# A change to a kernel

A Trainium2 kernel in raw Bass. Each change is traced through the code before it is run; then its result is given, and at the end why.

## The inputs

From the reference program:

~~~python
kernel_name = 'mk_flamingo_gated_d2_seqx_r8_99fe43'
~~~

The reference program's inputs, by name, type and shape:

~~~text
x: float32 [4, 512, 128]
ctx_1024: float32 [4, 77, 128]
g_xattn: float32 [2]
g_ffn: float32 [2]
L0_xattn_Wq: float32 [128, 128]
L0_xattn_bq: float32 [128]
L0_xattn_Wkv: float32 [128, 256]
L0_xattn_bkv: float32 [256]
L0_xattn_Wp: float32 [128, 128]
L0_xattn_bp: float32 [128]
L0_ffn_router_W: float32 [128, 8]
L0_ffn_router_b: float32 [8]
L0_ffn_ln_g: float32 [8, 128]
L0_ffn_ln_b: float32 [8, 128]
L0_ffn_W1: float32 [8, 128, 512]
L0_ffn_b1: float32 [8, 512]
L0_ffn_W2: float32 [8, 512, 128]
L0_ffn_b2: float32 [8, 128]
L1_xattn_wq: float32 [128, 128]
L1_xattn_bq: float32 [128]
L1_xattn_wk: float32 [128, 128]
L1_xattn_bk: float32 [128]
L1_xattn_wv: float32 [128, 128]
L1_xattn_bv: float32 [128]
L1_xattn_wo: float32 [128, 128]
L1_xattn_bo: float32 [128]
L1_ffn_gate_w: float32 [8, 128]
L1_ffn_correction_bias: float32 [8]
L1_ffn_Wg: float32 [8, 128, 64]
L1_ffn_Wu: float32 [8, 128, 64]
L1_ffn_Wd: float32 [8, 64, 128]
L1_ffn_Wg_s: float32 [128, 64]
L1_ffn_Wu_s: float32 [128, 64]
L1_ffn_Wd_s: float32 [64, 128]
~~~

## The kernel

This version passes the check below. Parts that the changes do not touch are left out, as marked.

~~~python
import concourse.bass as bass
from concourse import mybir
from contextlib import ExitStack
F32 = mybir.dt.float32
F32R = mybir.dt.float32r
I32 = mybir.dt.int32
# ... lines 7 to 12 stand in the diff
Q = T * P
L = 2
S = 77
HD = 8
G = 4
HG = 4
H = G * HG
GW = HG * HD
KG = HG * S
C = -(-KG // P)
E = 8
FF = 512
FC = FF // P
I1 = 64
PAIRS = E // 2
# ... lines 28 to 34 left out
W1_AT, W2_AT, B1_AT, B2_AT = 0, FF, 2 * FF, 2 * FF + FC
WW = B2_AT + P
R_BK, R_BQ, R_BV, R_B1, R_LNG, R_LNB, R_GW = 0, 8, 16, 18, 50, 58, 66
ROWS = 74
CH = [(c * P) % S for c in range(C)]
def build(nc, I, out):
    ctx = ExitStack()
    with ctx:
        def sb(name, shape, dt=F32):
            return ctx.enter_context(nc.sbuf_tensor(name, shape, dt))
        def sem(name):
            return ctx.enter_context(nc.semaphore(name))
        X = sb("X", [P, B * T, P])
# ... lines 48 to 50 left out
        cols = sb("cols", [P, ROWS])
# ... lines 52 to 57 left out
        wpx = sb("wpx", [P, L, P])
        wkS = sb("wkS", [P, L, G, P])
        wqS = sb("wqS", [P, L, G, P])
# ... lines 61 to 65 left out
        rb = sb("rb", [P, E])
        cb = sb("cb", [P, E])
        rw = sb("rw", [P, E])
        w12 = sb("w12", [P, E, WW])
        wcur = sb("wcur", [P, 4, WW])
        wg1 = sb("wg1", [P, PAIRS + 1, P])
        wu1 = sb("wu1", [P, PAIRS + 1, P])
        wd1 = sb("wd1", [P, PAIRS + 1, P])
# ... lines 74 to 78 left out
        pickr = sb("pickr", [P, PAIRS, P], F32R)
# ... lines 80 to 83 left out
        Z = sb("Z", [P, 2, G, Q], F32R)
        qhi = sb("qhi", [P, G, Q], F32R)
        khi = qhi[:, :, 0:B * S]
        xT = sb("xT", [P, Q])
# ... lines 88 to 90 left out
        oT = sb("oT", [P, Q])
        st6w = sb("st6w", [P, 3 * T, 6])
        mv = sb("mv", [P, 3 * T, 2])
        ve = sb("ve", [P, 3 * T])
# ... lines 95 to 101 stand in the diff
        cmpa = sb("cmpa", [P, T, E, E])
# ... lines 103 to 106 left out
        t4 = sb("t4", [P, T])
        e2 = sb("e2", [P, T])
        ex = sb("ex", [P, T, E])
# ... lines 110 to 112 left out
        before = sb("before", [P, T + 1, E])
# ... lines 114 to 140 left out
        flatPr = Pr[:, :, :, :].rearrange("p s g q -> p (s g q)")
# ... lines 142 to 144 left out
        hid = flatPr[:, 10 * P:(10 + 2 * FC) * P].rearrange("p (i c n) -> p i c n", i=2, c=FC)
        flatW = wcur[:, :, :].rearrange("p i w -> p (i w)")
# ... lines 147 to 159 stand in the diff
        x_in = [sem(f"x_in{b}") for b in range(B)]
        ctx_in, rows_in, attw_in, small_in, w1_in, w2_in, b2_in, m1w_in = (sem(n) for n in (
            "ctx_in", "rows_in", "attw_in", "small_in", "w1_in", "w2_in", "b2_in", "m1w_in"))
        zeroed = sem("zeroed")
        consts = sem("consts")
        setup_ps, setup_sb, setup_act = sem("setup_ps"), sem("setup_sb"), sem("setup_act")
        dstep, astep, pstep = sem("dstep"), sem("astep"), sem("pstep")
        xn_ready, xt_ps, xt_sb, v_ps, v_sb, q_ps, qh_sb, z_sb = (sem(n) for n in (
# ... lines 168 to 184 stand in the diff
            "n3_ready", "t3_ps", "t3_sb", "l3_ps", "l3_sb", "e3_sb", "c3_sb", "c3_ps", "c3h_sb", "c3l_sb"))
        g_ps, u_ps, c_ps, sg_sb, su_sb, h3_sb, y3_ps, x_out = (sem(n) for n in (
            "g_ps", "u_ps", "c_ps", "sg_sb", "su_sb", "h3_sb", "y3_ps", "x_out"))
        stored = sem("stored")
        LN = L * B
        block = ctx.enter_context(nc.Block())
        def tails(eng, experts, done):
            eng.wait_ge(table_sb, 1)
            for e in experts:
                row = eng.value_load(tailI[0:1, e:e + 1], min_val=0, max_val=E * R)
                eng.dma_start(xs_dram[bass.ds(row, P), :], zero[:, :]).then_inc(done, 16)
        @block.sync
        def _(sp):
# ... lines 198 to 200 left out
            sp.dma_start(ctx_sb[:, :, :], I["ctx_1024"].rearrange("b k d -> k b d")).then_inc(ctx_in, 16)
# ... lines 202 to 206 left out
            sp.dma_start(w12[:, :, B2_AT:B2_AT + P],
                         I["L0_ffn_b2"].rearrange("(o e) n -> o e n", o=1).broadcast_to([P, E, P])).then_inc(b2_in, 16)
            sp.wait_ge(zeroed, 4)
            for w, name in ((wg1, "L1_ffn_Wg"), (wu1, "L1_ffn_Wu")):
                sp.dma_start(w[:, 0:PAIRS, :].rearrange("p a (e i) -> p (a e) i", e=2),
                             I[name].rearrange("e d i -> d e i")).then_inc(m1w_in, 16)
                sp.dma_start(w[:, PAIRS, 0:I1], I[name + "_s"]).then_inc(m1w_in, 16)
            for two in range(2):
                sp.dma_start(wd1[I1 * two:I1 * (two + 1), 0:PAIRS, :],
                             I["L1_ffn_Wd"].rearrange("(a e) i n -> e i a n", e=2)[two]).then_inc(m1w_in, 16)
            sp.dma_start(wd1[0:I1, PAIRS, :], I["L1_ffn_Wd_s"]).then_inc(m1w_in, 16)
            sp.wait_ge(consts, 1)
            sp.dma_start(xs_dram[E * R:E * R + P, :], zero[:, :]).then_inc(idle_zero, 16)
            tails(sp, range(0, E, 2), tails_sp)
            def load_tile(i, ring):
# ... lines 222 to 228 stand in the diff
            def store_tile(i, ring):
                sp.wait_ge(yo_sb, i + 1)
                sp.dma_start(y_dram[bass.ds(i * P, P), :], yo[:, ring, :]).then_inc(y_st[ring], 16)
            for i in range(4):
                load_tile(i, i)
            with sp.Fori(1, NT // 4) as k:
                for u in range(4):
                    sp.wait_ge(t_ps, k * 4 + (u - 3))
                    load_tile(k * 4 + u, u)
                    store_tile(k * 4 + (u - 4), u)
            for i in range(NT // 4 * 4, NT):
                sp.wait_ge(t_ps, i - 3)
# ... lines 241 to 244 left out
            for b in range(B):
                sp.wait_ge(x_out, b + 1)
# ... lines 247 to 249 left out
        M1W = 16 * 7
        @block.gpsimd
        def _(pool):
            n = [0]
            def link(ins):
                n[0] += 1
                ins.then_inc(pstep, 1)
                pool.wait_ge(pstep, n[0])
# ... lines 258 to 293 left out
            link(pool.iota(tileI[:, :], pattern=[[1, NT]], base=0, channel_multiplier=0))
# ... lines 295 to 301 stand in the diff
            link(pool.memset(mpad[:, :, :], 0.0))
            link(pool.memset(gpad[:, :, :], 0.0))
            pool.tensor_copy(pickr[:, :, :], pick[:, :, :]).then_inc(consts, 1)
            def keys(s):
                l, b = divmod(s, B)
                pool.wait_ge(setup_sb, 3 + l)
                if s >= 2:
                    pool.wait_ge(s_ps, G * C * (s - 1))
                for g in range(G):
                    o = K4[:, s % 2, g, 0:KG].rearrange("p (h k) -> p h k", h=HG)
                    k = kst[:, l, g, S * b:S * (b + 1)]
                    pool.tensor_tensor(o, k.unsqueeze(1).broadcast_to([P, HG, S]),
                                       maskK[:, g, :].unsqueeze(2).broadcast_to([P, HG, S]),
                                       ALU.mult).then_inc(k4_ready, 1)
            def add_bias(s):
                l, b = divmod(s, B)
                if l == 0:
                    pool.wait_ge(setup_sb, 5)
# ... lines 320 to 352 stand in the diff
            def gather(b):
                for t in range(T):
                    for k, dst in enumerate((y1, y2)):
                        pool.indirect_dma_start(
                            out=dst[:, T * b + t, :], in_=y_dram, out_offset=None,
# ... lines 358 to 372 stand in the diff
            bkv = I["L0_xattn_bkv"].rearrange("(g h x) -> g h x", g=G, h=HG)
# ... lines 374 to 384 left out
            eng.dma_start(rows[R_LNG:R_LNG + E, :], I["L0_ffn_ln_g"]).then_inc(rows_in, 16)
            eng.dma_start(rows[R_LNB:R_LNB + E, :], I["L0_ffn_ln_b"]).then_inc(rows_in, 16)
            eng.dma_start(rows[R_GW:R_GW + E, :], I["L1_ffn_gate_w"]).then_inc(rows_in, 16)
# ... lines 388 to 396 left out
            eng.dma_start(rb[:, :], I["L0_ffn_router_b"].rearrange("(o n) -> o n", o=1).broadcast_to([P, E])).then_inc(small_in, 16)
            eng.dma_start(cb[:, :], I["L1_ffn_correction_bias"].rearrange("(o n) -> o n", o=1).broadcast_to([P, E])).then_inc(small_in, 16)
# ... lines 399 to 409 left out
            def x_copy(s):
                eng.wait_ge(xt_ps, s + 1)
                eng.activation(xT[:, :], ps[:, F, :], ACT.Copy).then_inc(xt_sb, 1)
            def q_upper(s, g):
                l = s // B
# ... lines 415 to 421 stand in the diff
                if s >= 2:
                    eng.wait_ge(s_ps, G * C * (s - 1))
                eng.activation(Z[3 * GW:3 * GW + H, s % 2, :, :],
                               ps[3 * GW:3 * GW + H, F, :].unsqueeze(1).broadcast_to([H, G, Q]),
                               ACT.Copy).then_inc(mz_sb, 1)
            def exps(s, c, g):
                i = G * C * s + G * c + g
                n = C * s + c
                eng.wait_ge(s_ps, i + 1)
                if n >= 2 and g == 0:
                    eng.wait_ge(pv_done, n - 1)
                eng.activation(Pr[:, n % 2, g, :], ps[:, S0 + i % 2, :], ACT.Exp, scale=SCALE).then_inc(p_sb, 1)
            def route_copy(b):
                eng.wait_ge(xa_ps, b + 1)
                eng.activation(xaT[:, :], ps[:, RB, :], ACT.Copy).then_inc(xa_sb, 1)
# ... lines 437 to 462 stand in the diff
                for g in range(G):
# ... lines 464 to 491 stand in the diff
            tails(eng, range(1, E, 2), tails_act)
# ... lines 493 to 503 left out
                    gelu(k * 4 + u, u % 2, u % 4)
# ... lines 505 to 514 stand in the diff
                return nc.tensor.matmul(o, w, x, start=start, stop=stop)
            pe.wait_ge(pstep, 2)
            pe.wait_ge(rows_in, 16 * 18)
            nc.tensor.transpose(ps[:, F, 0:ROWS], rows[:, :], ident[0:ROWS, 0:ROWS]).then_inc(setup_ps, 1)
# ... lines 519 to 537 left out
            def front_x(s):
                pe.wait_ge(xn_ready, s + 1)
                if s % B:
                    pe.wait_ge(mz_sb, s)
                for t in range(T):
                    ins = nc.tensor.transpose(ps[:, F, P * t:P * (t + 1)], xn[:, T * (s % B) + t, :], ident[:, :])
# ... lines 544 to 551 stand in the diff
                ins.then_inc(v_ps, 1)
            def front_q(s, g):
# ... lines 554 to 566 stand in the diff
                    if t == 0:
                        pe.wait_ge(k4_ready, G * s + g + 1)
                    if j < 3:
                        pe.wait_ge(z_sb, G * (s + 1))
                    else:
                        pe.wait_ge(mx_done, T * G * s + j - 2)
                    mm(ps[:, F + j % 3, 0:KG], Z[0:3 * GW, s % 2, g, P * t:P * (t + 1)],
                       K4[0:3 * GW, s % 2, g, 0:KG]).then_inc(mx_ps, 1)
            def front_m(s):
                pe.wait_ge(mx_done, T * G * (s + 1))
                for t in range(T):
                    ins = mm(ps[:, F, P * t:P * (t + 1)], mpad[:, t, :], ident[:, :])
                ins.then_inc(mt_ps, 1)
            def scores(s, c, g):
# ... lines 581 to 588 stand in the diff
            def pv(s, c):
                n = C * s + c
                pe.wait_ge(p_sb, G * (n + 1))
# ... lines 592 to 600 stand in the diff
                        ins = nc.tensor.matmul(ps[cols_g, bank, :], w[:, cols_g], Pr[:, n % 2, g, :],
                                               start=c == 0, stop=c == C - 1, tile_position=(0, GW * g))
                ins.then_inc(pv_done, 1)
            def w1_bias(s):
                pe.wait_ge(mx_done, T * G * min(s + 2, B))
                pe.wait_ge(w1_in, 16 * E)
                for e in (2 * s, 2 * s + 1):
                    for c in range(FC):
                        i = FC * (e % 2) + c
                        ins = mm(ps[:, F + 2, i:i + 1], w12[:, e, W1_AT + P * c:W1_AT + P * (c + 1)], cols[:, R_LNB + e:R_LNB + e + 1])
                ins.then_inc(b1_ps, 1)
# ... lines 612 to 618 stand in the diff
                    ins = nc.tensor.transpose(ps[:, bank, P * t:P * (t + 1)], src(t), ident[:, :])
                ins.then_inc(done, 1)
            def route_x(b):
# ... lines 622 to 625 left out
            def route_logits(b):
# ... lines 627 to 630 left out
            def route_places(b):
# ... lines 632 to 635 left out
            def mix_x(b):
                pe.wait_ge(n3_ready, b + 1)
                if b:
                    pe.wait_ge(c3l_sb, b)
                else:
                    pe.wait_ge(get_sb, 1)
                transposed(RB, lambda t: xn[:, T * b + t, :], t3_ps)
# ... lines 643 to 680 stand in the diff
                front_x(s0)
                front_v(s0)
                for g in range(G):
                    front_q(s0, g)
                for t in range(T):
# ... lines 686 to 729 stand in the diff
            route_places(B - 1)
            pe.wait_ge(row_sb, B)
            mm(ps[:, RB, 0:E], ones[:, :], before[:, T, :]).then_inc(count_ps, 1)
# ... lines 733 to 773 left out
            tile_out(i - 1, (i - 1) % 2, (i - 1) % 4)
# ... lines 775 to 784 stand in the diff
            def link(ins):
                n[0] += 1
                ins.then_inc(dstep, 1)
                dve.wait_ge(dstep, n[0])
# ... lines 789 to 805 left out
            def scaled(m, dst, src, at=0):
                for t in range(m):
                    ins = dve.tensor_scalar(dst(t), src(t), mv[:, t, 0:1], rs[:, at + t:at + t + 1], ALU.subtract, ALU.mult)
                return ins
# ... lines 810 to 876 left out
            def v_mask(s):
                dve.wait_ge(v_ps, s + 1)
                if s >= 2:
                    dve.wait_ge(pv_done, C * (s - 1))
                dve.tensor_tensor(V4[:, s % 2, :, :], ps[:, F + 1, 0:C * P].rearrange("p (c n) -> p c n", c=C),
                                  maskV[:, :, :], ALU.mult).then_inc(v_sb, 1)
            def z_rows(s, g):
                l = s // B
# ... lines 885 to 891 stand in the diff
            def maxima(s, t):
                for g in range(G):
                    j = G * t + g
                    dve.wait_ge(mx_ps, T * G * s + j + 1)
                    at = 3 * GW + HG * g
                    dve.tensor_reduce(mpad[:, t, at:at + HG], ps[:, F + j % 3, 0:KG].rearrange("p (h k) -> p h k", h=HG),
                                      AX.X, ALU.max).then_inc(mx_done, 1)
            def normalise(s):
                dve.wait_ge(pv_done, C * (s + 1))
                link(dve.reciprocal(rden[:, :], ps[:, D, :]))
# ... lines 902 to 915 stand in the diff
                j = R_B1 + 2 * FC * s
                dve.tensor_tensor(w12[:, 2 * s:2 * s + 2, B1_AT:B1_AT + FC],
                                  ps[:, F + 2, 0:2 * FC].rearrange("p (e c) -> p e c", e=2),
# ... lines 919 to 932 stand in the diff
            def route_choice(b):
# ... lines 934 to 944 left out
                dve.tensor_tensor(t4[:, :], t4[:, :], l1[:, :], ALU.subtract).then_inc(dif_sb, 1)
# ... lines 946 to 952 left out
            def route_rows(b):
# ... lines 954 to 964 left out
                link(dve.tensor_scalar(w_first[:, b, :], l1[:, :], tg[:, 2:3], None, ALU.mult))
                link(dve.tensor_tensor(w_second[:, b, :], w_first[:, b, :], e2[:, :], ALU.mult))
# ... lines 967 to 976 stand in the diff
                link(dve.tensor_tensor(lg[:, :, :], ex[:, :, :], cb[:, :].unsqueeze(1).broadcast_to([P, T, E]), ALU.add))
                two = lg[:, :, :].rearrange("p t (g e) -> p t g e", e=2)
                link(dve.tensor_tensor(gsc[:, :, :], two[:, :, :, 0], two[:, :, :, 1], ALU.add))
                ranks(gsc[:, :, :], E // 2, rank[:, :, 0:E // 2])
                link(dve.tensor_scalar(gsc[:, :, :], rank[:, :, 0:E // 2], 2.0, None, ALU.is_lt))
                link(dve.tensor_tensor(two, two, gsc[:, :, :].unsqueeze(3).broadcast_to([P, T, E // 2, 2]), ALU.mult))
                ranks(lg[:, :, :], E, rank[:, :, :])
                link(dve.tensor_scalar(rank[:, :, :], rank[:, :, :], 4.0, None, ALU.is_lt))
                link(dve.tensor_tensor(ex[:, :, :], ex[:, :, :], rank[:, :, :], ALU.mult))
                link(dve.tensor_reduce(t4[:, :], ex[:, :, :], AX.X, ALU.add))
# ... lines 987 to 1015 stand in the diff
                for y, w in ((y1, w_first), (y2, w_second)):
                    for t in range(T):
                        x = X[:, T * b + t, :]
                        ins = dve.scalar_tensor_tensor(out=x, in0=y[:, T * b + t, :], scalar=w[:, b, t:t + 1], in1=x,
                                                       op0=ALU.mult, op1=ALU.add)
                    if y is y1:
                        link(ins)
                ins.then_inc(combined, 1)
                dve.wait_ge(combined, b + 1)
                norm(T, lambda t: xn[:, T * b + t, :], lambda t: X[:, T * b + t, :]).then_inc(xn_ready, 1)
            def attention(l):
                s0 = l * B
# ... lines 1028 to 1030 left out
                if l == 0:
                    for b in range(1, B):
                        dve.wait_ge(x_in[b], 16)
                    norm(3 * T, lambda t: xn[:, T + t, :], lambda t: X[:, T + t, :]).then_inc(xn_ready, 3)
                else:
# ... lines 1036 to 1070 stand in the diff
            dve.wait_ge(count_ps, 1)
            link(dve.tensor_copy(count[:, :], ps[:, RB, 0:E]))
# ... lines 1073 to 1130 left out
            tile_x(i + 1, (i + 1) % 2)
# ... lines 1132 to 1143 stand in the diff
        "L1_xattn_bk", "L1_xattn_wv", "L1_xattn_bv", "L1_xattn_wo", "L1_xattn_bo", "L1_ffn_gate_w",
# ... lines 1145 to 1160 left out
~~~

## The check

Each version is built for the chip and then run in the instruction-level simulator with its race detector on. The run must end, and the outputs must be finite and agree with the reference within bounds. A version can fail by a data race, a semaphore race, a deadlock, NaN or inf, wrong values, a read of memory that it has not written, or a refusal by the build. The simulator fills memory that was never written with NaN and refuses most reads of bytes that still belong to an earlier tile.

## Change 1, to the kernel above

~~~diff
--- before.py
+++ after.py
@@ -7,6 +7,7 @@
 ALU = mybir.AluOpType
 ACT = mybir.ActivationFunctionType
 AX = mybir.AxisListType
+HP = 64
 P = 128
 B = 4
 T = 4
@@ -95,7 +96,7 @@
         rs = sb("rs", [P, 3 * T])
         rt = sb("rt", [P, 3 * T])
         xa = sb("xa", [P, T, P])
-        xh = sb("xh", [P, T, P])
+        xh = sb("xh", [P, 2, T, P])
         xaT = sb("xaT", [P, Q])
         lg = sb("lg", [P, T, E])
         lw = sb("lw", [P, T, E])
@@ -147,13 +148,16 @@
         y1 = flatW[:, 0:N].rearrange("p (t n) -> p t n", n=P)
         y2 = flatW[:, N:2 * N].rearrange("p (t n) -> p t n", n=P)
         gpad = sb("gpad", [P, T, P])
-        cwT = sb("cwT", [P, Q], F32R)
-        x3T = xaT
+        cwT = sb("cwT", [P, B // 2, Q], F32R)
         w2flat = w12[:, :, :].rearrange("p e w -> p (e w)")
-        hT = w2flat[:, 0:(PAIRS + 1) * Q].rearrange("p (a q) -> p a q", q=Q)
-        sg = w2flat[:, (PAIRS + 1) * Q:(PAIRS + 3) * Q].rearrange("p (a q) -> p a q", q=Q)
+        part = lambda i, m, mem: mem[:, i * Q:(i + m) * Q].rearrange("p (a q) -> p a q", q=Q)
+        x3T = part(0, B, w2flat)
+        hT = part(B, 2 * (PAIRS + 1), w2flat)
+        sg = part(0, 2, flatPr)
         ps = ctx.enter_context(nc.psum_tensor("ps", [P, 8, 512], F32))
         S0, O, D, F, RB = 0, 2, 3, 4, 7
+        QB = (F, F + 2, F + 1, F)
+        G3, U3, C3, Y3 = 0, F, F + 2, O
         TX, HB, YB = 0, 2, 4
         xs_dram = nc.dram_tensor("expert_rows", [(E + 1) * R, P], F32).ap()
         y_dram = nc.dram_tensor("expert_out", [NT * P, P], F32).ap()
@@ -168,17 +172,19 @@
             "xn_ready", "xt_ps", "xt_sb", "v_ps", "v_sb", "q_ps", "qh_sb", "z_sb"))
         k4_ready, mx_ps, mx_done, mt_ps, mz_sb = (sem(n) for n in (
             "k4_ready", "mx_ps", "mx_done", "mt_ps", "mz_sb"))
-        s_ps, p_sb, pv_done, o_read, ot_sb, proj_ps, res_done = (sem(n) for n in (
-            "s_ps", "p_sb", "pv_done", "o_read", "ot_sb", "proj_ps", "res_done"))
+        s_ps, p_sb, pv_done, ot_sb, proj_ps, res_done = (sem(n) for n in (
+            "s_ps", "p_sb", "pv_done", "ot_sb", "proj_ps", "res_done"))
         b1_ps, b1_sb, w1_scaled, bias_sb = (sem(n) for n in ("b1_ps", "b1_sb", "w1_scaled", "bias_sb"))
         xa_ready, xa_ps, xa_sb, lg_ps, dif_sb, e2_sb, both_sb, place_ps, row_sb = (sem(n) for n in (
             "xa_ready", "xa_ps", "xa_sb", "lg_ps", "dif_sb", "e2_sb", "both_sb", "place_ps", "row_sb"))
-        scattered, idle_zero, tails_sp, tails_act = (sem(n) for n in ("scattered", "idle_zero", "tails_sp", "tails_act"))
+        scattered = [sem(f"scattered{b}") for b in range(B)]
+        idle_zero, tails_sp, tails_act = (sem(n) for n in ("idle_zero", "tails_sp", "tails_act"))
         count_ps, table_sb, get_sb = (sem(n) for n in ("count_ps", "table_sb", "get_sb"))
         xg_in = [sem(f"xg_in{i}") for i in range(4)]
         y_st = [sem(f"y_st{i}") for i in range(4)]
         t_ps, xg_sb, wc_sb, h_ps, a_sb, y_ps, yo_sb = (sem(n) for n in (
             "t_ps", "xg_sb", "wc_sb", "h_ps", "a_sb", "y_ps", "yo_sb"))
+        gates_zero = sem("gates_zero")
         gathered = [sem(f"gathered{i}") for i in range(B)]
         combined = sem("combined")
         n3_ready, t3_ps, t3_sb, l3_ps, l3_sb, e3_sb, c3_sb, c3_ps, c3h_sb, c3l_sb = (sem(n) for n in (
@@ -222,7 +228,8 @@
                 row = sp.value_load(offsetI[0:1, bass.ds(i, 1)], min_val=0, max_val=E * R)
                 sp.dma_start(xg[:, ring, :], xs_dram[bass.ds(row, P), :]).then_inc(xg_in[ring], 16)
             sp.wait_ge(table_sb, 1)
-            sp.wait_ge(scattered, 16 * 2 * B * T)
+            for b in range(B):
+                sp.wait_ge(scattered[b], 16 * 2 * T)
             sp.wait_ge(idle_zero, 16)
             sp.wait_ge(tails_sp, 16 * (E // 2))
             sp.wait_ge(tails_act, 16 * (E // 2))
@@ -295,7 +302,7 @@
             link(pool.tensor_copy(tileno[:, :], tileI[:, :]))
             link(pool.memset(before[:, 0, :], 0.0))
             link(pool.memset(pick[:, :, :], 0.0))
-            for r in (0, 32):
+            for r in (0, 32, 64, 96):
                 m = pick[r:r + E, :, :].rearrange("p a (e i) -> p a e i", e=2)
                 link(pool.affine_select(out=m, in_=m, compare_op=ALU.not_equal, fill=1.0, base=0,
                                         pattern=[[-2, PAIRS], [-1, 2], [0, I1]], channel_multiplier=1))
@@ -320,33 +327,26 @@
                 pool.wait_ge(xn_ready, s + 1)
                 xb = X[:, T * b:T * (b + 1), :]
                 pool.tensor_tensor(xb, xb, bpx[:, l, :].unsqueeze(1).broadcast_to([P, T, P]), ALU.add).then_inc(bias_sb, 1)
-            def scale_w1(s):
-                pool.wait_ge(b1_ps, s + 1)
-                for e in (2 * s, 2 * s + 1):
-                    w = w12[:, e, W1_AT:W1_AT + FF]
-                    pool.tensor_scalar(w, w, cols[:, R_LNG + e:R_LNG + e + 1], None, ALU.mult).then_inc(w1_scaled, 1)
             def scatter(b):
                 for t in range(T):
                     if t == 0:
                         pool.wait_ge(row_sb, b + 1)
                     for k in range(2):
                         pool.indirect_dma_start(
-                            out=xs_dram, in_=xh[:, t, :], in_offset=None,
+                            out=xs_dram, in_=xh[:, b % 2, t, :], in_offset=None,
                             out_offset=bass.IndirectOffsetOnAxis(ap=rowI[:, k, b, t:t + 1], axis=0),
-                        ).then_inc(scattered, 16)
+                        ).then_inc(scattered[b], 16)
             keys(0)
             keys(1)
             add_bias(0)
-            for s in range(B):
-                if s >= 1:
-                    keys(s + 1)
+            add_bias(1)
+            keys(2)
+            for s in range(1, B):
                 if s + 1 < B:
                     add_bias(s + 1)
-                if s >= 1:
-                    scatter(s - 1)
-                scale_w1(s)
+                keys(s + 2)
+                scatter(s - 1)
             scatter(B - 1)
-            keys(B + 1)
             pool.wait_ge(get_sb, 1)
             for u in range(4):
                 pool.wait_ge(y_st[u], 16 * len(range(u, NT, 4)))
@@ -358,15 +358,15 @@
                             in_offset=bass.IndirectOffsetOnAxis(ap=getI[:, k, T * b + t:T * b + t + 1], axis=0),
                         ).then_inc(gathered[b], 16)
             gather(0)
+            pool.memset(cwT[:, :, :].bitcast(F32), 0.0).then_inc(gates_zero, 1)
             gather(1)
             add_bias(B)
             add_bias(B + 1)
             gather(2)
             gather(3)
-            for s in range(B, 2 * B):
-                if B + 1 < s + 1 < 2 * B:
-                    keys(s + 1)
-                    add_bias(s + 1)
+            for s in range(B + 1, 2 * B - 1):
+                keys(s + 1)
+                add_bias(s + 1)
         @block.scalar
         def _(eng):
             eng.wait_ge(zeroed, 2)
@@ -415,7 +415,7 @@
                 eng.wait_ge(q_ps, G * s + g + 1)
                 if s >= 1:
                     eng.wait_ge(z_sb, G * (s - 1) + g + 1)
-                eng.activation(qhi[GW:2 * GW, g, :], ps[GW:2 * GW, F + g % 3, :], ACT.Identity,
+                eng.activation(qhi[GW:2 * GW, g, :], ps[GW:2 * GW, QB[g], :], ACT.Identity,
                                bias=cols[GW:2 * GW, R_BQ + G * l + g:R_BQ + G * l + g + 1]).then_inc(qh_sb, 1)
             def m_rows(s):
                 eng.wait_ge(mt_ps, s + 1)
@@ -437,26 +437,26 @@
             def route_exp(b):
                 eng.wait_ge(dif_sb, b + 1)
                 eng.activation(e2[:, :], t4[:, :], ACT.Exp).then_inc(e2_sb, 1)
+            def scale_w1(s):
+                eng.wait_ge(b1_ps, s + 1)
+                for e in (2 * s, 2 * s + 1):
+                    w = w12[:, e, W1_AT:W1_AT + FF]
+                    eng.activation(w, w, ACT.Copy, scale=cols[:, R_LNG + e:R_LNG + e + 1]).then_inc(w1_scaled, 1)
             def mix_copy(b):
                 eng.wait_ge(t3_ps, b + 1)
-                if b:
-                    eng.wait_ge(u_ps, b * (PAIRS + 1))
-                eng.activation(x3T[:, :], ps[:, RB, :], ACT.Copy).then_inc(t3_sb, 1)
+                eng.activation(x3T[:, b, :], ps[:, RB, :], ACT.Copy).then_inc(t3_sb, 1)
             def mix_exp(b):
                 eng.wait_ge(l3_sb, b + 1)
                 eng.activation(ex[:, :, :], lw[:, :, :], ACT.Exp).then_inc(e3_sb, 1)
             def mix_gates(b):
                 eng.wait_ge(c3_ps, b + 1)
-                if b:
-                    eng.wait_ge(c_ps, b * PAIRS)
-                eng.activation(cwT[0:E, :], ps[0:E, RB, :], ACT.Copy).then_inc(c3h_sb, 1)
-            def mix_silu(b):
-                for a in range(PAIRS + 1):
-                    i = b * (PAIRS + 1) + a
-                    eng.wait_ge(g_ps, i + 1)
-                    if i >= 2:
-                        eng.wait_ge(su_sb, i - 1)
-                    eng.activation(sg[:, i % 2, :], ps[:, S0, :], ACT.Silu).then_inc(sg_sb, 1)
+                at = b % 2 * HP
+                eng.activation(cwT[at:at + E, b // 2, :], ps[at:at + E, RB, :], ACT.Copy).then_inc(c3h_sb, 1)
+            def mix_silu(i):
+                eng.wait_ge(g_ps, i + 1)
+                if i >= 2:
+                    eng.wait_ge(su_sb, i - 1)
+                eng.activation(sg[:, i % 2, :], ps[:, G3 + i % 2, :], ACT.Silu).then_inc(sg_sb, 1)
             def attention(l):
                 s0 = l * B
                 x_copy(s0)
@@ -464,28 +464,30 @@
                     q_upper(s0, g)
                 m_rows(s0)
                 for s in range(s0, s0 + B):
-                    more = s + 1 < s0 + B
-                    rb = s - s0 - 1 if s > s0 else None
+                    more, prev = s + 1 < s0 + B, s > s0
+                    p = s - s0 - 1
                     for i in range(G * C):
                         exps(s, i // G, i % G)
-                        if more and i == 0:
+                        if more and i == 1:
                             x_copy(s + 1)
-                        if more and i == 5:
+                        if more and i == 3:
                             q_upper(s + 1, 0)
-                        if rb is not None and i == 5:
-                            (route_copy if l == 0 else mix_copy)(rb)
-                        if more and i in (6, 7):
-                            q_upper(s + 1, i - 5)
+                            q_upper(s + 1, 1)
+                        if prev and i == 7:
+                            (route_copy if l == 0 else mix_copy)(p)
                         if more and i == 7:
+                            q_upper(s + 1, 2)
                             q_upper(s + 1, 3)
-                        if rb is not None and i == (9 if l == 0 else 7):
-                            (route_exp if l == 0 else mix_exp)(rb)
-                        if l == 1 and rb is not None and i == 9:
-                            mix_gates(rb)
+                        if l == 1 and prev and i == 7:
+                            mix_exp(p)
                     if more:
                         m_rows(s + 1)
-                    if l == 1 and rb is not None:
-                        mix_silu(rb)
+                    if l == 0:
+                        if prev:
+                            route_exp(p)
+                        scale_w1(s)
+                    elif prev:
+                        mix_gates(p)
             attention(0)
             route_copy(B - 1)
             route_exp(B - 1)
@@ -505,10 +507,16 @@
             gelu(NT - 2, (NT - 2) % 2, (NT - 2) % 4)
             gelu(NT - 1, (NT - 1) % 2, (NT - 1) % 4)
             attention(1)
+            PA = PAIRS + 1
+            for i in range(2):
+                mix_silu(i)
             mix_copy(B - 1)
             mix_exp(B - 1)
+            for i in range(2, PA):
+                mix_silu(i)
             mix_gates(B - 1)
-            mix_silu(B - 1)
+            for i in range(PA, B * PA):
+                mix_silu(i)
         @block.tensor
         def _(pe):
             def mm(o, w, x, start=True, stop=True):
@@ -544,8 +552,6 @@
                 ins.then_inc(xt_ps, 1)
             def front_v(s):
                 l, b = divmod(s, B)
-                if s % B >= 2:
-                    pe.wait_ge(res_done, s - 1)
                 rep = ctxT[:, b, :, :].rearrange("p r k -> p (r k)")
                 for c in range(C):
                     ins = mm(ps[:, F + 1, P * c:P * (c + 1)], rep[:, CH[c]:CH[c] + P], wv[:, l, :])
@@ -554,13 +560,13 @@
                 l = s // B
                 if g == 0:
                     pe.wait_ge(xt_sb, s + 1)
-                if g == 1:
+                if g == 1 and 2 <= s < B:
+                    pe.wait_ge(b1_sb, s - 1)
+                if g == 2:
                     pe.wait_ge(v_sb, s + 1)
-                if g == 2 and 2 <= s < B:
-                    pe.wait_ge(b1_sb, s - 1)
                 if g == 3:
                     pe.wait_ge(z_sb, G * s + 1)
-                mm(ps[:, F + g % 3, :], wqS[:, l, g, :], xT[:, :]).then_inc(q_ps, 1)
+                mm(ps[:, QB[g], :], wqS[:, l, g, :], xT[:, :]).then_inc(q_ps, 1)
             def front_mx(s, t):
                 for g in range(G):
                     j = G * t + g
@@ -581,8 +587,6 @@
                 i = G * C * s + G * c + g
                 if c == 0 and g == 0:
                     pe.wait_ge(mz_sb, s + 1)
-                if s > B + 1 and c == 0 and g < 2:
-                    pe.wait_ge(su_sb, (s - B - 1) * (PAIRS + 1))
                 if i >= 2:
                     pe.wait_ge(p_sb, i - 1)
                 mm(ps[:, S0 + i % 2, :], K4[:, s % 2, g, P * c:P * (c + 1)], Z[:, s % 2, g, :]).then_inc(s_ps, 1)
@@ -592,9 +596,7 @@
                 if c == 0:
                     pe.wait_ge(v_sb, s + 1)
                     if s:
-                        pe.wait_ge(o_read, s)
-                    if s > B + 1:
-                        pe.wait_ge(x_out, s - B - 1)
+                        pe.wait_ge(res_done, s)
                 for bank, w in ((O, V4[:, s % 2, c, :]), (D, maskV[:, c, :])):
                     for g in range(G):
                         cols_g = slice(GW * g, GW * (g + 1))
@@ -612,7 +614,7 @@
             def project(s):
                 pe.wait_ge(ot_sb, s + 1)
                 for t in range(T):
-                    ins = mm(ps[:, F + 1, P * t:P * (t + 1)], oT[:, P * t:P * (t + 1)], wpx[:, s // B, :])
+                    ins = mm(ps[:, D, P * t:P * (t + 1)], oT[:, P * t:P * (t + 1)], wpx[:, s // B, :])
                 ins.then_inc(proj_ps, 1)
             def transposed(bank, src, done):
                 for t in range(T):
@@ -643,38 +645,34 @@
             def mix_logits(b):
                 pe.wait_ge(t3_sb, b + 1)
                 for t in range(T):
-                    ins = mm(ps[:, RB, E * t:E * (t + 1)], x3T[:, P * t:P * (t + 1)], cols[:, R_GW:R_GW + E])
+                    ins = mm(ps[:, RB, E * t:E * (t + 1)], x3T[:, b, P * t:P * (t + 1)], cols[:, R_GW:R_GW + E])
                 ins.then_inc(l3_ps, 1)
             def mix_gates(b):
                 pe.wait_ge(c3_sb, b + 1)
                 transposed(RB, lambda t: gpad[:, t, :], c3_ps)
-            def mix(b, last_slot):
-                if b == 0:
-                    pe.wait_ge(m1w_in, M1W)
-                for a in range(PAIRS + 1):
-                    i = b * (PAIRS + 1) + a
+            def mix_pair(i):
+                b, a = divmod(i, PAIRS + 1)
+                if i >= 2:
+                    pe.wait_ge(sg_sb, i - 1)
+                mm(ps[:, G3 + i % 2, :], wg1[:, a, :], x3T[:, b, :]).then_inc(g_ps, 1)
+                if i >= 2:
+                    pe.wait_ge(su_sb, i - 1)
+                mm(ps[:, U3 + i % 2, :], wu1[:, a, :], x3T[:, b, :]).then_inc(u_ps, 1)
+                if a < PAIRS:
                     if a == 0:
-                        pe.wait_ge(p_sb, G * C * (last_slot + 1))
-                        pe.wait_ge(o_read, last_slot + 1)
+                        pe.wait_ge(c3l_sb, b + 1)
                     if i:
-                        pe.wait_ge(sg_sb, i)
-                    mm(ps[:, S0, :], wg1[:, a, :], x3T[:, :]).then_inc(g_ps, 1)
-                    if i:
-                        pe.wait_ge(su_sb, i)
-                    mm(ps[:, S0 + 1, :], wu1[:, a, :], x3T[:, :]).then_inc(u_ps, 1)
-                    if a < PAIRS:
-                        if a == 0:
-                            pe.wait_ge(c3l_sb, b + 1)
-                        if i:
-                            pe.wait_ge(h3_sb, i)
-                        mm(ps[:, O, :], pickr[:, a, :], cwT[:, :]).then_inc(c_ps, 1)
+                        pe.wait_ge(h3_sb, i)
+                    half = slice(b % 2 * HP, b % 2 * HP + HP)
+                    mm(ps[:, C3, :], pickr[half, a, :], cwT[half, b // 2, :]).then_inc(c_ps, 1)
+            def mix_out(b):
                 pe.wait_ge(h3_sb, (b + 1) * (PAIRS + 1))
-                if b:
-                    pe.wait_ge(x_out, b)
+                if b >= 2:
+                    pe.wait_ge(x_out, b - 1)
                 for t in range(T):
                     for a in range(PAIRS + 1):
-                        ins = mm(ps[:, D, P * t:P * (t + 1)], hT[:, a, P * t:P * (t + 1)], wd1[:, a, :],
-                                 a == 0, a == PAIRS)
+                        ins = mm(ps[:, Y3 + b % 2, P * t:P * (t + 1)], hT[:, b % 2 * (PAIRS + 1) + a, P * t:P * (t + 1)],
+                                 wd1[:, a, :], a == 0, a == PAIRS)
                 ins.then_inc(y3_ps, 1)
             def attention(l):
                 s0 = l * B
@@ -686,44 +684,53 @@
                     front_mx(s0, t)
                 front_m(s0)
                 for s in range(s0, s0 + B):
-                    n = s + 1 if s + 1 < s0 + B else None
-                    rb = s - s0 - 1 if s > s0 else None
-                    sc = iter([(s, i // G, i % G) for i in range(G * C)])
-                    step = lambda k=1: [scores(*next(sc)) for _ in range(k)]
-                    front = lambda f, *a: n is not None and f(n, *a)
-                    side = lambda f: rb is not None and f(rb)
-                    step()
-                    front(front_x)
-                    step()
-                    front(front_v)
-                    step(2)
-                    front(front_q, 0)
-                    step()
-                    side(route_x if l == 0 else mix_x)
-                    step()
-                    front(front_q, 1)
-                    step()
-                    front(front_q, 2)
-                    step()
-                    front(front_q, 3)
-                    side(route_logits if l == 0 else mix_logits)
+                    n, more, prev = s + 1, s + 1 < s0 + B, s > s0
+                    p = s - s0 - 1
+                    scores(s, 0, 0)
+                    scores(s, 0, 1)
+                    if more:
+                        front_x(n)
+                    if prev:
+                        project(s - 1)
+                    scores(s, 0, 2)
+                    scores(s, 0, 3)
+                    if more:
+                        front_v(n)
+                        front_q(n, 0)
+                        front_q(n, 1)
+                    scores(s, 1, 0)
+                    scores(s, 1, 1)
                     pv(s, 0)
-                    front(front_mx, 0)
-                    step(2)
+                    scores(s, 1, 2)
+                    scores(s, 1, 3)
+                    if prev:
+                        (route_x if l == 0 else mix_x)(p)
+                    if more:
+                        front_q(n, 2)
+                        front_q(n, 3)
+                    if prev:
+                        (route_logits if l == 0 else mix_logits)(p)
+                    if more:
+                        front_mx(n, 0)
+                    scores(s, 2, 0)
                     pv(s, 1)
-                    front(front_mx, 1)
-                    side(route_places if l == 0 else mix_gates)
-                    step()
-                    front(front_mx, 2)
-                    step()
-                    pv(s, 2)
-                    front(front_mx, 3)
-                    front(front_m)
+                    if more:
+                        front_mx(n, 1)
+                    scores(s, 2, 1)
+                    if more:
+                        front_mx(n, 2)
+                    scores(s, 2, 2)
+                    if more:
+                        front_mx(n, 3)
+                    scores(s, 2, 3)
+                    if more:
+                        front_m(n)
                     if l == 0:
                         w1_bias(s)
-                    project(s)
-                    if l == 1 and rb is not None:
-                        mix(rb, s)
+                    pv(s, 2)
+                    if prev:
+                        (route_places if l == 0 else mix_gates)(p)
+                project(s)
             attention(0)
             route_x(B - 1)
             route_logits(B - 1)
@@ -775,10 +782,23 @@
             tile_out(i, i % 2, i % 4)
             pe.wait_ge(yo_sb, NT)
             attention(1)
+            PA = PAIRS + 1
+            pe.wait_ge(m1w_in, M1W)
+            pe.wait_ge(p_sb, G * C * LN)
+            pe.wait_ge(res_done, LN)
+            mix_pair(0)
+            mix_pair(1)
             mix_x(B - 1)
             mix_logits(B - 1)
+            for i in range(2, PA):
+                mix_pair(i)
             mix_gates(B - 1)
-            mix(B - 1, 2 * B - 1)
+            for b in range(1, B):
+                for i in range(b * PA, (b + 1) * PA):
+                    mix_pair(i)
+                    if i == b * PA:
+                        mix_out(b - 1)
+            mix_out(B - 1)
         @block.vector
         def _(dve):
             n = [0]
@@ -885,7 +905,7 @@
                 dve.wait_ge(qh_sb, G * s + g + 1)
                 if s >= 2:
                     dve.wait_ge(s_ps, G * C * (s - 1))
-                dve.scalar_tensor_tensor(out=Z[0:3 * GW, s % 2, g, :], in0=ps[0:3 * GW, F + g % 3, :],
+                dve.scalar_tensor_tensor(out=Z[0:3 * GW, s % 2, g, :], in0=ps[0:3 * GW, QB[g], :],
                                          scalar=cols[0:3 * GW, R_BQ + G * l + g:R_BQ + G * l + g + 1],
                                          in1=qhi[0:3 * GW, g, :].bitcast(F32),
                                          op0=ALU.add, op1=ALU.subtract).then_inc(z_sb, 1)
@@ -902,14 +922,12 @@
                 if s:
                     dve.wait_ge(proj_ps, s)
                 dve.tensor_tensor(oT[:, :], ps[:, O, :], rden[:, :], ALU.mult).then_inc(ot_sb, 1)
-                dve.wait_ge(ot_sb, s + 1)
-                dve.tensor_copy(rt[:, :], rs[:, :]).then_inc(o_read, 1)
             def residual(s):
                 l, b = divmod(s, B)
                 xb = X[:, T * b:T * (b + 1), :]
                 dve.wait_ge(proj_ps, s + 1)
                 dve.wait_ge(bias_sb, s + 1)
-                ins = dve.tensor_tensor(xb, xb, ps[:, F + 1, :].rearrange("p (t n) -> p t n", t=T), ALU.add)
+                ins = dve.tensor_tensor(xb, xb, ps[:, D, :].rearrange("p (t n) -> p t n", t=T), ALU.add)
                 ins.then_inc(res_done, 1)
             def b1_copy(s):
                 dve.wait_ge(b1_ps, s + 1)
@@ -919,14 +937,14 @@
                                   cols[:, j:j + 2 * FC].rearrange("p (e c) -> p e c", e=2), ALU.add).then_inc(b1_sb, 1)
             def route_norms(b):
                 dve.wait_ge(res_done, b + 1)
-                if b:
-                    dve.wait_ge(scattered, 16 * 2 * T * b)
+                if b >= 2:
+                    dve.wait_ge(scattered[b - 2], 16 * 2 * T)
                 moments(T, lambda t: X[:, T * b + t, :])
                 link(dve.scalar_tensor_tensor(out=ve[:, T:2 * T], in0=ve[:, 0:T], scalar=EPS, in1=mv[:, 0:T, 1],
                                               op0=ALU.mult, op1=ALU.add))
                 rsqrt(2 * T)
                 scaled(T, lambda t: xa[:, t, :], lambda t: X[:, T * b + t, :]).then_inc(xa_ready, 1)
-                link(scaled(T, lambda t: xh[:, t, :], lambda t: X[:, T * b + t, :], T))
+                link(scaled(T, lambda t: xh[:, b % 2, t, :], lambda t: X[:, T * b + t, :], T))
                 xb = X[:, T * b:T * (b + 1), :]
                 link(dve.scalar_tensor_tensor(out=xb, in0=xa[:, :, :], scalar=tg[:, 2:3], in1=xb,
                                               op0=ALU.mult, op1=ALU.add))
@@ -967,10 +985,11 @@
             def mix_norm(b):
                 dve.wait_ge(res_done, B + b + 1)
                 norm(T, lambda t: xn[:, T * b + t, :], lambda t: X[:, T * b + t, :]).then_inc(n3_ready, 1)
-            def mix_choice(b):
+            def mix_logits(b):
                 dve.wait_ge(l3_ps, b + 1)
                 dve.tensor_scalar(lw[:, :, :], ps[:, RB, 0:T * E].rearrange("p (t e) -> p t e", t=T),
                                   -1.0, 88.0, ALU.mult, ALU.min).then_inc(l3_sb, 1)
+            def mix_choice(b):
                 dve.wait_ge(e3_sb, b + 1)
                 link(dve.tensor_scalar(ex[:, :, :], ex[:, :, :], 1.0, None, ALU.add))
                 link(dve.reciprocal(ex[:, :, :], ex[:, :, :]))
@@ -987,29 +1006,33 @@
                 link(dve.tensor_scalar(t4[:, :], t4[:, :], 1e-20, None, ALU.add))
                 link(dve.reciprocal(t4[:, :], t4[:, :]))
                 link(dve.tensor_scalar(t4[:, :], t4[:, :], ROUTED_SCALE, None, ALU.mult))
-                dve.tensor_tensor(gpad[:, :, 0:E], ex[:, :, :], t4[:, :].unsqueeze(2).broadcast_to([P, T, E]),
+                at = b % 2 * HP
+                dve.tensor_tensor(gpad[:, :, at:at + E], ex[:, :, :], t4[:, :].unsqueeze(2).broadcast_to([P, T, E]),
                                   ALU.mult).then_inc(c3_sb, 1)
             def mix_gates(b):
                 dve.wait_ge(c3h_sb, b + 1)
-                dve.tensor_tensor(cwT[32:32 + E, :], ps[0:E, RB, :], cwT[0:E, :].bitcast(F32),
+                at = b % 2 * HP
+                dve.tensor_tensor(cwT[at + 32:at + 32 + E, b // 2, :], ps[at:at + E, RB, :],
+                                  cwT[at:at + E, b // 2, :].bitcast(F32),
                                   ALU.subtract).then_inc(c3l_sb, 1)
-            def mix(b):
-                for a in range(PAIRS + 1):
-                    i = b * (PAIRS + 1) + a
-                    dve.wait_ge(sg_sb, i + 1)
-                    dve.wait_ge(u_ps, i + 1)
-                    if b:
-                        dve.wait_ge(y3_ps, b)
-                    dve.tensor_tensor(hT[:, a, :], sg[:, i % 2, :], ps[:, S0 + 1, :], ALU.mult).then_inc(su_sb, 1)
-                    dve.wait_ge(su_sb, i + 1)
-                    if a < PAIRS:
-                        dve.wait_ge(c_ps, b * PAIRS + a + 1)
-                        dve.tensor_tensor(hT[:, a, :], hT[:, a, :], ps[:, O, :], ALU.mult).then_inc(h3_sb, 1)
-                    else:
-                        dve.tensor_copy(rt[:, 0:1], rs[:, 0:1]).then_inc(h3_sb, 1)
+            def mix_pair(i):
+                b, a = divmod(i, PAIRS + 1)
+                h = hT[:, b % 2 * (PAIRS + 1) + a, :]
+                dve.wait_ge(sg_sb, i + 1)
+                dve.wait_ge(u_ps, i + 1)
+                if b >= 2:
+                    dve.wait_ge(y3_ps, b - 1)
+                dve.tensor_tensor(h, sg[:, i % 2, :], ps[:, U3 + i % 2, :], ALU.mult).then_inc(su_sb, 1)
+                dve.wait_ge(su_sb, i + 1)
+                if a < PAIRS:
+                    dve.wait_ge(c_ps, b * PAIRS + a + 1)
+                    dve.tensor_tensor(h, h, ps[:, C3, :], ALU.mult).then_inc(h3_sb, 1)
+                else:
+                    dve.tensor_copy(rt[:, 0:1], rs[:, 0:1]).then_inc(h3_sb, 1)
+            def mix_residual(b):
                 dve.wait_ge(y3_ps, b + 1)
                 xb = X[:, T * b:T * (b + 1), :]
-                dve.scalar_tensor_tensor(out=xb, in0=ps[:, D, :].rearrange("p (t n) -> p t n", t=T),
+                dve.scalar_tensor_tensor(out=xb, in0=ps[:, Y3 + b % 2, :].rearrange("p (t n) -> p t n", t=T),
                                          scalar=tg[:, 3:4], in1=xb, op0=ALU.mult, op1=ALU.add).then_inc(x_out, 1)
             def combine(b):
                 dve.wait_ge(gathered[b], 16 * 2 * T)
@@ -1036,35 +1059,33 @@
                     combine(1)
                 for t in range(T):
                     maxima(s0, t)
+                def finish(s):
+                    normalise(s)
+                    if l == 0:
+                        b1_copy(s)
+                    residual(s)
+                    (route_norms if l == 0 else mix_norm)(s - s0)
                 for s in range(s0, s0 + B):
-                    more = s + 1 < s0 + B
-                    rb = s - s0 - 1 if s > s0 else None
+                    more, prev = s + 1 < s0 + B, s > s0
+                    p = s - s0 - 1
+                    if prev:
+                        finish(s - 1)
                     if more:
                         v_mask(s + 1)
                         for g in range(G):
                             z_rows(s + 1, g)
-                    if rb is not None:
-                        (route_choice if l == 0 else mix_choice)(rb)
+                    if l == 1 and prev:
+                        mix_logits(p)
                     if more:
-                        maxima(s + 1, 0)
-                        maxima(s + 1, 1)
-                    if rb is not None:
-                        (route_rows if l == 0 else mix_gates)(rb)
-                    if more:
-                        maxima(s + 1, 2)
-                    normalise(s)
-                    if more:
-                        maxima(s + 1, 3)
-                    residual(s)
-                    if l == 0:
-                        b1_copy(s)
-                        route_norms(s)
-                    else:
-                        if rb is not None:
-                            mix(rb)
-                        if s + 2 < s0 + B:
-                            combine(s + 2 - s0)
-                        mix_norm(s - s0)
+                        for t in range(T):
+                            maxima(s + 1, t)
+                    if prev:
+                        (route_choice if l == 0 else mix_choice)(p)
+                    if l == 1 and s + 2 < s0 + B:
+                        combine(s + 2 - s0)
+                    if prev:
+                        (route_rows if l == 0 else mix_gates)(p)
+                finish(s)
             attention(0)
             route_choice(B - 1)
             route_rows(B - 1)
@@ -1132,12 +1153,23 @@
             for i in range(NT - 3, NT):
                 tile_out(i, i % 2, i % 4, i // 4)
             dve.wait_ge(yo_sb, NT)
-            dve.memset(cwT[:, :].bitcast(F32), 0.0)
             combine(0)
             attention(1)
+            PA = PAIRS + 1
+            mix_pair(0)
+            mix_logits(B - 1)
+            mix_pair(1)
+            for i in range(2, PA):
+                mix_pair(i)
             mix_choice(B - 1)
+            mix_pair(PA)
             mix_gates(B - 1)
-            mix(B - 1)
+            mix_residual(0)
+            for i in range(PA + 1, B * PA):
+                mix_pair(i)
+                if i % PA == 0:
+                    mix_residual(i // PA - 1)
+            mix_residual(B - 1)
 _INS = ["x", "ctx_1024", "g_xattn", "g_ffn", "L0_xattn_Wq", "L0_xattn_bq", "L0_xattn_Wkv", "L0_xattn_bkv",
         "L0_xattn_Wp", "L0_xattn_bp", "L0_ffn_router_W", "L0_ffn_router_b", "L0_ffn_ln_g", "L0_ffn_ln_b",
         "L0_ffn_W1", "L0_ffn_b1", "L0_ffn_W2", "L0_ffn_b2", "L1_xattn_wq", "L1_xattn_bq", "L1_xattn_wk",
~~~

### Trace

1. Hunks in order.
 - `HP = 64`; `xh` gains a ring of 2 (+2 KiB per partition); `cwT` becomes `[P, 2, Q]` (+2 KiB).
 - `x3T` becomes a view of `w12`, as `hT` already is, and `sg` a view of `Pr`. `QB=(4,6,5,4)`, `G3=0`, `U3=4`, `C3=6`, `Y3=2`.
 - `o_read` goes; `scattered` becomes four semaphores; `gates_zero` is added. SP waits for each `scattered[b]`.
 - Pool: `pick` rows 64 and 96, `scale_w1` removed, keys/bias/scatter reordered, `cwT` memset added.
 - ACT: q banks, `scale_w1` added, mixer copies, gates and silu rearranged.
 - PE: q waits, `project` to bank D, mixer split into pairs and moved after attention.
 - DVE: `finish(s-1)` moved to the next trip, mixer split, memset removed.

2. Views. `FC=4`, so `B2_AT=1028`, `WW=1156` and `w2flat` has 9248 columns. `x3T` takes 0:2048 and `hT` takes 2048:7168, which fits and is disjoint. `sg` takes 0:1024 of `flatPr`'s 4096. `Pr`'s declaration is left out. The first `x3T` write waits on `t3_ps`, whose PE chain begins after `pe.wait_ge(yo_sb, NT)`, so the expert users of `w12` are finished. `sg` is written after `g_ps`, and that matmul follows the final `pv`. The full space total cannot be formed.

3. Q banks. q0 writes bank 4 after `xt_sb`. q1 writes bank 6: for n=2 it waits `b1_sb` 1, for n=3 `b1_sb` 2, the latest bias result there. q2 writes bank 5 after `v_sb`. q3 returns to 4 after `z_sb` G*s+1, whose DVE op itself waited `qh_sb`, so both q0 readers are done. `front_mx` waits for all four z rows before j=0..2.

4. Does `w1_bias(3)` overwrite bank 6 before `b1_copy(2)`? Trip 3 has no `front_q`, so the q1 wait is absent. DVE `finish(2)` runs `b1_copy(2)` before `residual(2)`, and `pv(3,0)` waits `res_done` 3, earlier on PE. Closed.

5. Bank D. `project(s-1)` overwrites the denominator after `ot_sb` s; the reciprocal was linked before that product. `pv(s,0)` overwrites O and D after `res_done` s, so both the oT product and the residual read are finished. The removed `o_read` is covered by this stronger chain.

6. Layer 0 by hand, s=1. PE issues two scores, `front_x(2)`, `project(0)`. DVE has done `normalise(0)` after `pv_done` 3, so `ot_sb` is 1. DVE then needs `proj_ps` 1 and `bias_sb` 1, both supplied. ACT after exp 1 copies x and after exp 3 copies q0 and q1, which PE issues after its fourth score. Exp 8 needs `pv_done` 4, supplied by `pv(1,0)`, which needs only exps 0..3. After exp 7 ACT meets `route_copy(0)`, then q2 and q3, the PE order. `route_exp(0)` needs the choice made after maxima. `scale_w1(1)` then needs `b1_ps` 2, issued before `pv(1,2)`. No cycle.

7. Pool against DVE. Pool order is keys 0,1; bias 0,1; keys 2; then bias 2, keys 3, scatter 0; bias 3, keys 4, scatter 1; keys 5, scatter 2; scatter 3. keys 3 needs `s_ps` 24, keys 4 needs 36, keys 5 needs 48. `route_norms(2)` needs scatter 0, behind keys 3. `route_norms(3)` needs scatter 1, behind keys 4, not keys 5. Bias 2 precedes residual 2, and bias 3 needs only `scatter(0)` before it. Each `scattered[b]` receives 8×16=128, exactly the waited total, so completions of another batch cannot fill it.

8. `scale_w1` on ACT: SBUF input and output with a per-partition scale. The Trainium skill's ScalarE page allows a `[128,1]` pointer scale. The raw W1 read ends before `b1_ps`, so the in-place write is ordered. Increments still total 8; the waiter is left out.

9. Gates. The four `pick` blocks start at 0, 32, 64, 96. For odd b, high values go to rows 64:72 and low values to 96:104; matmul contracts 64:128 on both operands. All starts are quadrant starts. Explicit `tile_position` is absent here, while `pv` gives it; the row start 64 is a legal array position, but how the builder infers it is not printed.

10. Who waits for `gates_zero`? No changed line does. Does ACT write `cwT` before Pool's zero? `mix_gates(0)` waits `c3_ps` ← `c3_sb` ← `res_done` 5 ← `bias_sb` 5, which is `add_bias(B)`, after the memset on Pool. The Trainium skill warns that a following Pool instruction may read another core's stale data, but each core finishes its share of N before N+1, and completion needs all eight. Thus finishing the later bias covers the memset. The same chain protects DVE's low rows and PE's reads.

11. Layer 1 attention. keys 4 and 5 already exist; keys 6 and 7 follow the gathers. In trip 4 DVE combines b=2, giving `xn_ready` 7 for the trip-5 `front_x(6)`. In trip 5, ACT copies `t3`, q2, q3, then waits `l3_sb`; PE sends q2, q3, logits and DVE does z rows, then logits. DVE's combine precedes `c3h_sb`, but its gather is independent of those gates. RB is reused only after `c3l_sb`. `gpad` is rewritten after the preceding transpose has completed through `c3h_sb`.

12. Mixer start. PE waits `p_sb` 96 and `res_done` 8, freeing banks 0..3; `front_m(7)` and `mz_sb` 8 cover 4..6. Pair 0: su reaches 1, h3 reaches 1. Pair 1 uses banks 1 and 5, and its C product waits h3 1. PE then does `mix_x(3)` and logits; ACT has silu 0,1 then copy and exp; DVE has pair 0, logits, pair 1. Pairs 2..4 match on all three. PE `mix_gates(3)` follows DVE `mix_choice(3)`; DVE pair 5 waits silu 5, which ACT runs after its gates and PE supplies after its transposes. DVE reads gates afterwards. No cycle.

13. Middle and end. Pair i waits `sg_sb` i-1 and `su_sb` i-1 for two-slot reuse; ACT has the same `su_sb` wait for `sg`. C3 waits h3 i. At i=10, `hT` half 0 is reused after `y3_ps` 1. At i=15, half 1 waits 2 and gates wait `c3l_sb` 4. `mix_out(2)` waits `x_out` 1, and `mix_out(3)` waits 2. The last pair is 19; h3 20 permits the last output, and `mix_residual(3)` gives `x_out` 4.

14. Values. Stale gate columns from another parity in `gpad` land in rows that neither the ACT nor the DVE copy reads. `xh[b % 2]` matches in scatter and norm. Each b writes its own `x3T` slot before use.

15. The forecast is a pass. The riskiest access is the ACT write to `cwT` against the unwaited Pool memset, closed by `dve.wait_ge(bias_sb, s + 1)`. Residual risk lies in space, the unseen `Pr` dtype, and the inferred row tile at 64.

Verdict before the run: it passes the check (chance of passing: 77 in 100).

### Result

The version passed the check.

## Why change 1 passed

A near version failed with a semaphore race:

~~~text
SemaphoreRace: DVE (I-3480) waits for semaphore $152 scattered >= 128, which can be met by Pool (I-525) (incremented it to 16), Pool (I-528) (incremented it to 32), Pool (I-531) (incremented it to 48), Pool (I-534) (incremented it to 64), Pool (I-537) (incremented it to 80), Pool (I-540) (incremented it to 96), Pool (I-543) (incremented it to 112), Pool (I-546) (incremented it to 128) and also by Pool (I-559) (incremented it to 144), Pool (I-562) (incremented it to 160), Pool (I-565) (incremented it to 176), Pool (I-568) (incremented it to 192), Pool (I-571) (incremented it to 208), Pool (I-574) (incremented it to 224), Pool (I-577) (incremented it to 240), Pool (I-580) (incremented it to 25 [cut]
~~~

From that version to this one:

~~~diff
--- before.py
+++ after.py
@@ -178,5 +178,6 @@
         xa_ready, xa_ps, xa_sb, lg_ps, dif_sb, e2_sb, both_sb, place_ps, row_sb = (sem(n) for n in (
             "xa_ready", "xa_ps", "xa_sb", "lg_ps", "dif_sb", "e2_sb", "both_sb", "place_ps", "row_sb"))
-        scattered, idle_zero, tails_sp, tails_act = (sem(n) for n in ("scattered", "idle_zero", "tails_sp", "tails_act"))
+        scattered = [sem(f"scattered{b}") for b in range(B)]
+        idle_zero, tails_sp, tails_act = (sem(n) for n in ("idle_zero", "tails_sp", "tails_act"))
         count_ps, table_sb, get_sb = (sem(n) for n in ("count_ps", "table_sb", "get_sb"))
         xg_in = [sem(f"xg_in{i}") for i in range(4)]
@@ -228,5 +229,6 @@
                 sp.dma_start(xg[:, ring, :], xs_dram[bass.ds(row, P), :]).then_inc(xg_in[ring], 16)
             sp.wait_ge(table_sb, 1)
-            sp.wait_ge(scattered, 16 * 2 * B * T)
+            for b in range(B):
+                sp.wait_ge(scattered[b], 16 * 2 * T)
             sp.wait_ge(idle_zero, 16)
             sp.wait_ge(tails_sp, 16 * (E // 2))
@@ -334,5 +336,5 @@
                             out=xs_dram, in_=xh[:, b % 2, t, :], in_offset=None,
                             out_offset=bass.IndirectOffsetOnAxis(ap=rowI[:, k, b, t:t + 1], axis=0),
-                        ).then_inc(scattered, 16)
+                        ).then_inc(scattered[b], 16)
             keys(0)
             keys(1)
@@ -937,5 +939,5 @@
                 dve.wait_ge(res_done, b + 1)
                 if b >= 2:
-                    dve.wait_ge(scattered, 16 * 2 * T * (b - 1))
+                    dve.wait_ge(scattered[b - 2], 16 * 2 * T)
                 moments(T, lambda t: X[:, T * b + t, :])
                 link(dve.scalar_tensor_tensor(out=ve[:, T:2 * T], in0=ve[:, 0:T], scalar=EPS, in1=mv[:, 0:T, 1],
~~~

The delicate place is the two-slot `xh`. `route_norms(2)` overwrites the slot that `scatter(0)` reads, while `scatter(1)` may be in flight from the other slot. With the old single slot, each batch's wait came before the write that the next scatter needed.

The near version kept one `scattered` semaphore and waited `16 * 2 * T * (b - 1)`, which is 128 for b=2. Its message lists eight Pool increments, from I-525 to I-546, that reach 128, then more from I-559 onward, likely `scatter(1)`. Either set could help meet the wait, so 128 did not prove that batch 0 had been read. The message gives the deciding rule: a wait must not be one that different increments can meet. The Trainium skill's DMA page gives the hardware ground: engines finish independently, so two DMAs in flight on one semaphore can fill each other's count.

Here `.then_inc(scattered[b], 16)` gives each batch its own counter. Eight DMAs bring it to exactly 128, and `dve.wait_ge(scattered[b - 2], 16 * 2 * T)` can be met only when all eight of that batch are complete. SP waits for all four counters. The chip was not run.

The trace in hindsight. The forecast was right. Step 7 decided it: 8×16=128 is "exactly the waited total". Step 15 ranked the `cwT` memset as riskier.

Step 6, "needs only exps 0..3", is false: `pv(1,0)` also waits `v_sb` 2 and `res_done` 1, both supplied. Step 7, "bias 3 needs only `scatter(0)` before it", is false: it also waits `xn_ready` 4 and stands behind `keys(3)`, which waits `s_ps` 24. Step 11, "RB is reused only after `c3l_sb`", is false: within a batch, logits reuse it after `t3_sb` and gates after `c3_sb`; `c3l_sb` guards the next batch.

Steps 2, 8 and 9 rested partly on left-out lines. The result settles for the build and simulator the space, the `Pr` dtype and the row start 64.

To carry over. When a DMA source buffer goes from one slot to two, check whether the next batch's DMAs can now increment the semaphore while ordered neither after the wait for the earlier batch nor after the increments that this wait counts; if so, such an order or an exact count on a semaphore per batch cures it.
